# A change to a kernel

A Trainium2 kernel in raw Bass. Each change is traced through the code before it is run; then its result is given, and at the end why.

## The inputs

From the reference program:

~~~python
kernel_name = 'mk_decoder_postln_d4_seqx_r8_7c8a6e'
~~~

The reference program's inputs, by name, type and shape:

~~~text
x: float32 [32, 128, 128]
ctx_512: float32 [32, 77, 64]
L0_attn_Wq: float32 [128, 128]
L0_attn_Wk: float32 [128, 128]
L0_attn_Wv: float32 [128, 128]
L0_attn_Wo: float32 [128, 128]
L0_xattn_Wq: float32 [128, 128]
L0_xattn_bq: float32 [128]
L0_xattn_Wk: float32 [64, 128]
L0_xattn_bk: float32 [128]
L0_xattn_Wv: float32 [64, 128]
L0_xattn_bv: float32 [128]
L0_ffn_Wfc_s: float32 [128, 512]
L0_ffn_bfc_s: float32 [512]
L0_ffn_Wproj_s: float32 [512, 128]
L0_ffn_bproj_s: float32 [128]
L0_ffn_Wr: float32 [128, 8]
L0_ffn_Wfc: float32 [8, 128, 512]
L0_ffn_bfc: float32 [8, 512]
L0_ffn_Wproj: float32 [8, 512, 128]
L0_ffn_bproj: float32 [8, 128]
L1_attn_Wq: float32 [4, 128, 128]
L1_attn_Wk: float32 [4, 128, 128]
L1_attn_Wv: float32 [4, 128, 128]
L1_attn_Wo: float32 [4, 128, 128]
L1_attn_bo: float32 [4, 128]
L1_attn_ln1_g: float32 [4, 128]
L1_attn_ln1_b: float32 [4, 128]
L1_attn_W1: float32 [4, 128, 512]
L1_attn_b1: float32 [4, 512]
L1_attn_W2: float32 [4, 512, 128]
L1_attn_b2: float32 [4, 128]
L1_attn_ln2_g: float32 [4, 128]
L1_attn_ln2_b: float32 [4, 128]
L1_xattn_Wq: float32 [128, 128]
L1_xattn_Wkv: float32 [256, 64]
L1_xattn_Wo: float32 [128, 128]
L1_ffn_gate_w: float32 [8, 128]
L1_ffn_gate_b: float32 [8]
L1_ffn_w0: float32 [8, 256, 128]
L1_ffn_b0: float32 [8, 256]
L1_ffn_w1: float32 [8, 256, 128]
L1_ffn_b1: float32 [8, 256]
L1_ffn_w2: float32 [8, 128, 256]
L1_ffn_b2: float32 [8, 128]
L2_attn_Wq: float32 [128, 128]
L2_attn_bq: float32 [128]
L2_attn_Wk: float32 [128, 128]
L2_attn_bk: float32 [128]
L2_attn_Wv: float32 [128, 128]
L2_attn_bv: float32 [128]
L2_attn_Wo: float32 [128, 128]
L2_attn_bo: float32 [128]
L2_xattn_ln1_g: float32 [128]
L2_xattn_ln1_b: float32 [128]
L2_xattn_ln2_g: float32 [128]
L2_xattn_ln2_b: float32 [128]
L2_xattn_a1_wq: float32 [16, 128, 32]
L2_xattn_a1_wk: float32 [16, 128, 32]
L2_xattn_a1_wv: float32 [16, 128, 32]
L2_xattn_a1_li1_w: float32 [512, 128]
L2_xattn_a1_li1_b: float32 [128]
L2_xattn_a1_lnx_g: float32 [128]
L2_xattn_a1_lnx_b: float32 [128]
L2_xattn_a1_lny_g: float32 [128]
L2_xattn_a1_lny_b: float32 [128]
L2_xattn_a1_ln3_g: float32 [128]
L2_xattn_a1_ln3_b: float32 [128]
L2_xattn_a1_li2_w: float32 [128, 512]
L2_xattn_a1_li2_b: float32 [512]
L2_xattn_a1_li3_w: float32 [512, 128]
L2_xattn_a1_li3_b: float32 [128]
L2_xattn_a2_wq: float32 [16, 128, 32]
L2_xattn_a2_wk: float32 [16, 64, 32]
L2_xattn_a2_wv: float32 [16, 64, 32]
L2_xattn_a2_li1_w: float32 [512, 128]
L2_xattn_a2_li1_b: float32 [128]
L2_xattn_a2_lnx_g: float32 [128]
L2_xattn_a2_lnx_b: float32 [128]
L2_xattn_a2_lny_g: float32 [64]
L2_xattn_a2_lny_b: float32 [64]
L2_xattn_a2_ln3_g: float32 [128]
L2_xattn_a2_ln3_b: float32 [128]
L2_xattn_a2_li2_w: float32 [128, 512]
L2_xattn_a2_li2_b: float32 [512]
L2_xattn_a2_li3_w: float32 [512, 128]
L2_xattn_a2_li3_b: float32 [128]
L2_ffn_weight: float32 [128, 128]
L3_attn_W_q: float32 [128, 128]
L3_attn_b_q: float32 [128]
L3_attn_W_k: float32 [128, 128]
L3_attn_b_k: float32 [128]
L3_attn_W_v: float32 [128, 128]
L3_attn_b_v: float32 [128]
L3_attn_W_o: float32 [128, 128]
L3_attn_b_o: float32 [128]
L3_attn_rel_k_table: float32 [5, 8]
L3_attn_rel_v_table: float32 [5, 8]
L3_xattn_Wq: float32 [128, 128]
L3_xattn_bq: float32 [128]
L3_xattn_Wk: float32 [64, 128]
L3_xattn_bk: float32 [128]
L3_xattn_Wv: float32 [64, 128]
L3_xattn_bv: float32 [128]
L3_ffn_Wq: float32 [128, 128]
L3_ffn_Wk: float32 [128, 128]
L3_ffn_Wv: float32 [128, 128]
L3_ffn_Wo: float32 [128, 128]
L3_ffn_bo: float32 [128]
L3_ffn_Wr: float32 [128, 8]
L3_ffn_We1: float32 [8, 128, 512]
L3_ffn_be1: float32 [8, 512]
L3_ffn_We2: float32 [8, 512, 128]
L3_ffn_be2: float32 [8, 128]
L3_ffn_ln1_g: float32 [128]
L3_ffn_ln1_b: float32 [128]
L3_ffn_ln2_g: float32 [128]
L3_ffn_ln2_b: float32 [128]
~~~

## The kernel

This version passes the check below. Parts that the changes do not touch are left out, as marked.

~~~python
from contextlib import ExitStack
import concourse.bass as bass
from concourse import mybir
F32 = mybir.dt.float32
BF16 = mybir.dt.bfloat16
I32 = mybir.dt.int32
U32 = mybir.dt.uint32
ALU = mybir.AluOpType
ACT = mybir.ActivationFunctionType
AX_X = mybir.AxisListType.X
P = 128
BATCH = 32
CTX_LEN, CTX_DIM = 77, 64
CHAINS = 2
PER = 4
GROUP = CHAINS * PER
GROUPS = BATCH // GROUP
TOK = PER * P
CTOK = PER * CTX_LEN
# ... lines 20 to 38 left out
OUTS = {}
# ... lines 40 to 43 left out
    for lv in ("L0", "L3"):
# ... lines 45 to 52 left out
    for lv in ("L2", "L3"):
# ... lines 54 to 87 left out
def streamed():
# ... lines 89 to 93 left out
    def piece(name, g, freed):
        entries = shared_pieces()[name]
        out.append(dict(name=tagged(name, g), group=g, entries=entries, column=at[name], width=columns(entries)[1],
                        freed=freed, block=None, outs=OUTS.get(name)))
    def blocks_of(name, glu):
        width = columns(expert_entries(glu))[1]
        for b in range(BLOCKS):
            out.append(dict(name=f"{name}_b{b}", group=None, entries=[], column=0, width=width, block=(name, b), outs=None,
                            freed=[("rows", (name, b))]))
    piece("L0_ffn_shared", 0, [("shared", ("L0_ffn", GROUPS - 1, c)) for c in range(CHAINS)])
    blocks_of("L0_ffn", False)
    for g in range(0, GROUPS, 2):
        for i in range(DEPTH):
# ... lines 107 to 117 stand in the diff
    at, out = 0, {}
    for name, n in entries:
        out[name] = (at, n)
        at += n
    return out, at
def tagged(name, g):
    return f"{name}#{g}"
# ... lines 125 to 127 left out
def sequence(part, g):
    seq = []
    X, ctx = f"x{g}", f"ctx{g}"
    def norm(name, src, after, dst, **k):
        seq.append(dict(kind="norm", name=name, src=src, after=after, dst=dst, eps=1e-5, g=None, add=None, behind=None,
                        centred=False) | k)
        return ("normed", name)
    def mha(name, src, after, res, dst, **k):
        seq.append(dict(kind="mha", name=name, src=src, after=after, res=res, dst=dst, D=8, nk=P, mask=None,
                        rope=False, rel=False, kv=None, kv_after=None, bias=False, bo=None, post=False,
                        linear=False, wipes=False, wiped=None) | k)
        return ("residual", name)
    def xattn(name, after):
        seq.append(dict(kind="xattn", name=name, src=X, after=after))
        return ("residual", name)
    def mlp(name, src, after, res, dst, adds, **k):
        seq.append(dict(kind="mlp", name=name, src=src, after=after, res=res, dst=dst, adds=adds) | k)
        return ("residual", name)
    def route(name, base, src, after, **k):
        seq.append(dict(kind="route", name=name, base=base, src=src, after=after, glu=False) | k)
# ... lines 148 to 156 stand in the diff
        e = xattn("L0_xattn", e)
        e = norm("L0_xattn_ln", "u", e, X, centred=True)
        route("L0_route", "L0_ffn", X, e, on="logits")
    elif part == 1:
        e = mha("L1_xattn", X, ("normed", "L1_attn_ln"), X, "u", nk=CTX_LEN, kv=ctx, kv_after=("ctx_loaded", "1"))
# ... lines 162 to 184 stand in the diff
        e = norm("L2_ffn_ln", "u", ("residual", "L2_ffn"), X, centred=True)
        e = mha("L3_attn", X, e, X, "u", mask="far", rel=True, bias=True, bo="L3_attn_bo",
                wiped="L2_a2")
        e = norm("L3_attn_ln", "u", e, X, centred=True)
        e = xattn("L3_xattn", e)
        e = norm("L3_xattn_ln", "u", e, X, centred=True)
        e = mha("L3_ffn", X, e, X, "u", bo="L3_ffn_bo")
        e = norm("L3_ffn_ln1", "u", e, X, g="L3_ffn_ln1", eps=1e-6, centred=True)
        route("L3_route", "L3_ffn", X, e, on="probs")
    else:
        e = combine("L3_combine", X)
        e = norm("L3_ffn_ln2", "u", e, "u", g="L3_ffn_ln2", eps=1e-6, add="y")
        e = norm("L3_ffn_ln", "u", e, X)
    for st in seq:
        st["group"], st["part"] = g, part
        for k in ("name", "behind", "wiped", "W1", "W2"):
# ... lines 201 to 206 left out
MIXTURES = [dict(kind="experts", name="L0_ffn", part=0, route="L0_route", combine="L0_combine", shared=True,
                 act=ACT.Gelu_apprx_tanh, glu=False),
            dict(kind="experts", name="L1_ffn", part=1, route="L1_route", combine="L1_combine", shared=False,
                 act=ACT.Silu, glu=True),
            dict(kind="experts", name="L3_ffn", part=2, route="L3_route", combine="L3_combine", shared=False,
                 act=ACT.Gelu, glu=False)]
# ... lines 213 to 219 stand in the diff
            out.append(dict(kind="layers", name="L1_layers"))
        if part in FLOWS:
            out.append(dict(kind="flow", name=f"flow{part}", flow=part))
        for g in range(GROUPS) if part not in FLOWS else ():
            out += sequence(part, g)
        if part < len(MIXTURES):
# ... lines 226 to 232 stand in the diff
    return [(at, "logits", route)] + [(at + 1 + i, "choose", route) for i in range(pairs)] + \
        [(count, "count", route), (count + 1, "rows", route), (count + 1, "gate", route)] + \
        [(count + i, "number", route) for i in range(4)] + [(count + 4, "divide", route)]
def crossed_steps(name, at):
    return [(at - 3, "x_keys", name), (at - 1, "x_queries", name), (at, "x_scores", name), (at + 1, "x_norm", name),
# ... lines 238 to 242 left out
STEPS = {
# ... lines 244 to 246 left out
    "L2_attn": HEAD + [(13, "squares", "L2_attn_ln"), (14, "variance", "L2_attn_ln"), (15, "squares", "L2_ln1"),
                       (16, "variance", "L2_ln1"), (17, "centre", "L2_a1_lnx"), (18, "variance", "L2_a1_lnx")],
    "L2_a1": WIDE_HEAD + [(13, "centre", "L2_a1_ln3"), (14, "variance", "L2_a1_ln3"), (15, "up", "L2_a1_mlp"),
# ... lines 250 to 282 left out
        for v, (st, c) in enumerate(self.visits):
# ... lines 284 to 299 left out
def segments(seq):
    out, combine, norms, prev = [], None, [], None
    for st in seq:
# ... lines 303 to 305 left out
        if st["kind"] == "combine":
# ... lines 307 to 309 left out
            combine = st
            continue
        out.append(dict(combine=combine, norms=norms, stage=st, prev=prev))
# ... lines 313 to 315 left out
        combine, norms, prev = None, [], st
    out.append(dict(combine=combine, norms=norms, stage=None, prev=prev))
# ... lines 318 to 363 left out
        before = self.tenant.get(i)
# ... lines 365 to 369 left out
def decoder(nc, io, known):
# ... lines 371 to 380 left out
    C = range(CHAINS)
    S = range(PER)
    groups_chains = [(g, c) for g in range(GROUPS) for c in C]
    items = [(c, s) for c in C for s in S]
    with ExitStack() as ctx:
        def sb(name, shape, dt=F32):
            return ctx.enter_context(nc.sbuf_tensor(name, shape, dt))
# ... lines 388 to 409 left out
        mask = {k: sb("mask_" + k, [P, P], BF16) for k in ("causal", "far")}
# ... lines 411 to 418 left out
        centred_biases = ["L2_attn_bo", "L3_attn_bo", "L0_xattn_bv", "L3_xattn_bv", "L3_ffn_bo"]
        centred_biases += [f"L1_{i}_{b}" for i in range(DEPTH) for b in ("bo", "b2")]
        wmean = sb("wmean", [P, len(centred_weights) + 1])
        out_bias = {n: sb("out_bias_" + n, [P, 1]) for n in ("L2_attn", "L3_attn")}
        B = {}
        for n in ("u", "y", "hn", "hn2", "sq", "part", "q", "k", "oL1"):
            B[n] = [sb(f"{n}_{c}", [P, TOK]) for c in C]
        for g in range(GROUPS):
            B[f"x{g}"] = [sb(f"x{g}_{c}", [P, TOK]) for c in C]
# ... lines 428 to 434 stand in the diff
        qT = [B["hn2"][c][0:64, :] for c in C]
        qd = [sb(f"qd{c}", [P, 4 * TOK]) for c in C]
        km = [sb(f"km{c}", [P, PER, 4, P]) for c in C]
        vm = [sb(f"vm{c}", [P, PER, 4, P]) for c in C]
        near = [qd[c][:].rearrange("p (s n) -> p s n", s=PER) for c in C]
# ... lines 440 to 482 left out
        before = sb("before", [P, P], BF16)
# ... lines 484 to 517 left out
        with nc.Block() as block:
# ... lines 519 to 522 left out
            def _(pool):
# ... lines 524 to 533 left out
                for name, back in (("causal", 0), ("far", -2)):
                    keep(mask[name], ALU.is_ge, MASKED, back, -1, 1).then_inc(shaped, 1)
# ... lines 536 to 568 left out
                    nc.vector.tensor_tensor(key_bias["L2_attn"][:, j // 2:j // 2 + 1], W("L2_attn_bk"), W("mask8")[:, j:j + 1],
                                            ALU.mult)
# ... lines 571 to 673 left out
        with nc.Block() as block:
            @block.tensor
            def _(pe):
# ... lines 677 to 679 left out
                def arrived(piece):
                    pe.wait_ge(*have(f"weights{slot_of[piece]}", piece))
# ... lines 682 to 692 left out
                        nc.tensor.matmul(b[:], identb[:], mask["causal"][:].unsqueeze(1).to_broadcast([P, 4, P]),
                                         start=True, stop=True)
# ... lines 695 to 697 left out
                        nc.tensor.matmul(b[:], identb[:], mask["causal"][:].unsqueeze(1).to_broadcast([P, 4, P]),
                                         start=True, stop=True)
# ... lines 700 to 728 left out
                def mha_head(st, c):
# ... lines 730 to 743 left out
                    if D == 32:
                        for t in range(4):
                            b = bank(("q_raw", n, c, t), ("q", (n, c, t)), ring)
                            nc.tensor.matmul(b[:, 0:TOK], W(n + "_wq")[:, t * P:(t + 1) * P], src[:],
                                             start=True, stop=True).then_inc(*made("q_raw", (n, c, t)))
                            b = bank(("k_raw", n, c, t), (k_copied(c), (n, c, t)), ring)
                            nc.tensor.matmul(b[:, 0:PER * nk], W(n + "_wk", rows)[:, t * P:(t + 1) * P],
                                             kv[:], start=True, stop=True).then_inc(*made("k_raw", (n, c, t)))
# ... lines 752 to 777 left out
                    if st["rel"]:
# ... lines 779 to 781 left out
                        pe.wait_ge(*have("near_prod", (n, c)))
# ... lines 783 to 789 left out
                def mha(st, second, then):
# ... lines 791 to 807 left out
                    def scores(t):
# ... lines 809 to 811 left out
                        if s == 0:
# ... lines 813 to 815 left out
                            else:
                                pe.wait_ge(*have("q", (n, c)))
                                pe.wait_ge(*have("k_masked_s", (n, c, J - 2)))
# ... lines 819 to 826 left out
                                    nc.tensor.matmul(b[:, 0:J * nk], identb[:], mask[st["mask"]][:].unsqueeze(1)
                                                     .to_broadcast([P, J, P]), start=True, stop=False)
# ... lines 829 to 953 left out
                                    nc.tensor.matmul(b[:, 0:4 * nk], identb[:], mask[st["mask"]][:].unsqueeze(1)
                                                     .to_broadcast([P, 4, P]), start=True, stop=False)
# ... lines 956 to 960 left out
                                    nc.tensor.matmul(b[:], mask[st["mask"]][:], identb[:].unsqueeze(1)
                                                     .to_broadcast([P, 4, P]), start=True, stop=False, skip_group_check=True)
# ... lines 963 to 1133 left out
                def mlp(st, second, then):
                    n = st["name"]
                    def up(c, m):
                        b = bank(("hid_raw", n, c, m), ("hid", (n, c, m)))
                        nc.tensor.matmul(b[:, 0:TOK], W(st["W1"])[:, m * P:(m + 1) * P], B[st["src"]][c][:],
                                         start=True, stop=True).then_inc(*made("hid_raw", (n, c, m)))
                    arrived(n)
                    pe.wait_ge(*input_of(st["after"], 0))
                    up(0, 0)
                    up(0, 1)
                    step(second)
                    up(0, 2)
                    up(0, 3)
                    warm(4)
                    pe.wait_ge(*input_of(st["after"], 1))
                    for m in range(4):
                        up(1, m)
                    for c in C:
                        b = bank(("proj", n, c), ("acc_taken" if st["adds"] else "residual", (n, c)))
                        for m in range(4):
                            pe.wait_ge(*have("hid", (n, c, m)))
                            ins = nc.tensor.matmul(b[:, 0:TOK], W(st["W2"])[:, m * P:(m + 1) * P], hid[c][:, m, :],
                                                   start=(m == 0), stop=(m == 3))
                            if m == 3:
                                ins.then_inc(*made("proj", (n, c)))
                            if c and m in (1, 3):
                                step(then)
# ... lines 1161 to 1276 left out
                def combine(st, c):
                    n = st["name"]
                    b = bank(("proj", n, c), ("residual", (n, c)), "turned")
                    pe.wait_ge(*have("mixed", (n, c)))
                    for s in S:
                        ins = nc.tensor.transpose(cols(b, s), back[c][:, 0, s, :], ident[:])
                    ins.then_inc(*made("proj", (n, c)))
# ... lines 1284 to 1293 left out
                def layers(st, second, then):
                    drain(second)
                    def scores(n, c, s):
                        if s == 0:
                            pe.wait_ge(*have("q", (n, c)))
                            pe.wait_ge(*have("k_masked_s", (n, c, 0)))
# ... lines 1300 to 1302 left out
                            nc.tensor.matmul(b[:, 0:2 * P], identb[:], mask["causal"][:].unsqueeze(1).to_broadcast([P, 2, P]),
                                             start=True, stop=False)
# ... lines 1305 to 1347 left out
                    def queries_and_keys(g, c, i):
# ... lines 1349 to 1351 left out
                        pe.wait_ge(*have("normed", (tagged(f"L1_{i}_ln1", g), c)))
# ... lines 1353 to 1360 left out
                            ins = nc.tensor.matmul(cols(b, s), cols(B["hn"][c], s), layer_weight(i, g, "Wlin"), start=True,
                                                   stop=True)
# ... lines 1363 to 1367 left out
                            ins = nc.tensor.matmul(cols(b, s), cols(B["hn"][c], s), layer_weight(i, g, "Wv"), start=True,
                                                   stop=True)
# ... lines 1370 to 1383 left out
                    def up(g, c, i):
# ... lines 1385 to 1387 left out
                        pe.wait_ge(*have("normed", (tagged(f"L1_{i}_ln2", g), c)))
                        for m in range(4):
                            b = bank(("hid_raw", n, c, m), ("hid", (n, c, m)), "layer")
                            nc.tensor.matmul(b[:, 0:TOK], layer_weight(i, g, "W1")[:, m * P:(m + 1) * P], B["u"][c][:],
                                             start=True, stop=True).then_inc(*made("hid_raw", (n, c, m)))
# ... lines 1393 to 1397 left out
                            ins = nc.tensor.matmul(b[:, 0:TOK], layer_weight(i, g, "W2")[:, m * P:(m + 1) * P], hid[c][:, m, :],
                                                   start=(m == 0), stop=(m == 3))
# ... lines 1400 to 1436 left out
                def flow(stage, second, then):
# ... lines 1438 to 1440 left out
                    def queries_arrived(st, c):
# ... lines 1442 to 1445 left out
                        else:
                            pe.wait_ge(*have("q", (n, c)))
                            pe.wait_ge(*have("k_masked_s", (n, c, 2)))
# ... lines 1449 to 1462 left out
                                    nc.tensor.matmul(b[:, 0:4 * nk], identb[:], mask[st["mask"]][:].unsqueeze(1)
                                                     .to_broadcast([P, 4, P]), start=True, stop=False)
# ... lines 1465 to 1573 left out
                    def keys(ts, st, c):
                        n, nk, g = st["name"], st["nk"], st["group"]
                        src = source(st, c, "k")
                        if st["D"] == 32:
                            if ts[0] == 0:
                                weights_here(st, c, "_qk")
                            rows = P if st["kv"] == "hn2" else CTX_DIM
                            for t in ts:
                                b = bank(("k_raw", n, c, t), ("k_copy", (n, c, t)), "work")
                                nc.tensor.matmul(b[:, 0:PER * nk], piece_weight(untagged(n)[0], g, "wk")[0:rows, t * P:(t + 1) * P],
                                                 src, start=True, stop=True).then_inc(*made("k_raw", (n, c, t)))
                            return
                        for which in ("k", "ks") if st["rope"] else ("k",):
                            freed = "k" if st["rope"] else "near_prod" if st["rel"] else "k_masked_s"
                            b = bank((which + "_raw", n, c), (freed, (n, c) if freed != "k_masked_s" else (n, c, 2)), "work")
                            nc.tensor.matmul(b[:, 0:PER * nk], weight(st, which), src, start=True, stop=True
                                             ).then_inc(*made(which + "_raw", (n, c)))
                    def queries(ts, st, c):
                        n, g = st["name"], st["group"]
                        src = source(st, c, "q")
                        if st["D"] == 32:
                            for t in ts:
                                b = bank(("q_raw", n, c, t), ("q", (n, c, t)), "work")
                                nc.tensor.matmul(b[:, 0:TOK], piece_weight(untagged(n)[0], g, "wq")[:, t * P:(t + 1) * P],
                                                 src, start=True, stop=True).then_inc(*made("q_raw", (n, c, t)))
                            return
                        for which in ("q", "qs") if st["rope"] else ("q",):
# ... lines 1601 to 1621 left out
                    def diagonals(_, st, c):
                        n = st["name"]
                        b = bank(("diag_raw", n, c), ("diag", (n, c)), "work")
                        pe.wait_ge(*have("near_prod", (n, c)))
# ... lines 1626 to 1658 left out
                    def up(name, st, c):
                        g = st["group"]
                        mlp = stage_of(name, g, "mlp")
                        n = mlp["name"]
                        weights_here(mlp, c, "")
                        pe.wait_ge(*input_of(mlp["after"], c))
# ... lines 1665 to 1683 left out
                    def x_keys(name, st, c):
# ... lines 1685 to 1688 left out
                        nc.tensor.matmul(b[:, 0:CTOK], W(name + "_Wk", CTX_DIM), ctx_g[:], start=True, stop=True
                                         ).then_inc(*made("k_raw", (n, c)))
                        rows_of(None, n, c, ctx_g, W(name + "_Wv", CTX_DIM), CTX_DIM, CTX_LEN, P, "work")
                    def x_queries(name, st, c):
# ... lines 1693 to 1696 left out
                        nc.tensor.matmul(b[:, 0:TOK], W(name + "_Wq"), B[crossed["src"]][c][:], start=True, stop=True
                                         ).then_inc(*made("q_raw", (n, c)))
# ... lines 1699 to 1804 left out
            def _(act):
# ... lines 1806 to 1817 left out
                def inverse_deviation(st, c):
                    n, rows, w = st["name"], st.get("rows", P), st.get("cols", TOK)
                    rs = B["rs"][c][0:rows, 0:w]
                    if st["behind"]:
                        act.wait_ge(*have("normed", (st["behind"], c)))
                    act.wait_ge(*have("variance", (n, c)))
                    nc.scalar.activation(rs, banks.where(("variance", n, c))[0:rows, 0:w], ACT.Ln,
                                         bias=eps[st["eps"]][0:rows], scale=float(P // rows)).then_inc(*made("log_var", (n, c)))
                    act.wait_ge(*have("log_var", (n, c)))
                    nc.scalar.activation(rs, rs, ACT.Exp, scale=-0.5).then_inc(*made("rstd", (n, c)))
                def mha_head(st, c):
                    n, nk, D = st["name"], st["nk"], st["D"]
                    J = per_block(st)
                    if D == 32:
                        for t in range(4):
                            if c == 0:
                                act.wait_ge(*have("k_raw", (n, c, t)))
# ... lines 1835 to 1844 left out
                    for j in range(0, J, 2):
                        out, keys, sel = masked_keys(st, c, j)
                        nc.scalar.activation(out, keys, ACT.Copy, scale=sel).then_inc(*made("k_masked_s", (n, c, j)))
# ... lines 1848 to 1866 left out
                def keyed_mha(st, second, then):
# ... lines 1868 to 1896 left out
                    for t in range(GROUP + 2):
# ... lines 1898 to 1908 left out
                        if t == PER + 1 and untagged(n)[0] == "L3_ffn":
                            g = st["group"]
                            for c in C:
                                act.wait_ge(*input_of(("normed", tagged("L3_xattn_ln", g)), c))
# ... lines 1913 to 1917 left out
                def mha(st, second, then):
# ... lines 1919 to 1986 left out
                def layers(st, second, then):
# ... lines 1988 to 1994 left out
                    def soften(t, n, c, s):
                        for r in range(2):
# ... lines 1997 to 1999 left out
                            for j in range(2):
                                at = 4 * r + j
                                ins = nc.scalar.activation(item_probs[t % 2][:, r, j, :],
                                                           banks.where(("scores", n, c, s, r))[:, j * P:(j + 1) * P], ACT.Exp,
                                                           bias=rowmax[t % 2][:, at:at + 1],
# ... lines 2005 to 2010 left out
                    def deviation(name, c):
# ... lines 2012 to 2014 left out
                        nc.scalar.activation(B["rs"][c][:], banks.where(("variance", name, c))[:, 0:TOK], ACT.Ln,
                                             bias=eps[1e-5][:]).then_inc(*made("log_var", (name, c)))
# ... lines 2017 to 2025 left out
                    def gelus(g, c, i):
                        n = tagged(f"L1_{i}_mlp", g)
                        tables(special[ACT.Gelu])
                        for m in range(4):
                            act.wait_ge(*have("hid_raw", (n, c, m)))
                            nc.scalar.activation(hid[c][:, m, :], banks.where(("hid_raw", n, c, m))[:, 0:TOK], ACT.Gelu,
                                                 bias=W(f"L1_{i}_b1")[:, m:m + 1]).then_inc(*made("hid", (n, c, m)))
# ... lines 2033 to 2109 left out
                def mlp(st, second, then):
                    n = st["name"]
                    drain(second)
                    tables(special[ACT.Gelu])
                    for c in C:
                        for m in range(4):
                            act.wait_ge(*have("hid_raw", (n, c, m)))
                            nc.scalar.activation(hid[c][:, m, :], banks.where(("hid_raw", n, c, m))[:, 0:TOK], ACT.Gelu,
                                                 bias=W(st["b1"])[:, m:m + 1]).then_inc(*made("hid", (n, c, m)))
                    tables(common)
                    step(then)
                    step(then)
# ... lines 2122 to 2200 left out
                def flow(stage, second, then):
# ... lines 2202 to 2227 left out
                    def exps(t, st, c, s, rows):
# ... lines 2229 to 2235 left out
                        for r in rows:
                            act.wait_ge(*have("row_max", (n, c, s, rows[-1] if st["rel"] else r)))
                            for j in range(4):
                                ins = nc.scalar.activation(probs[t % 2][:, r, j, 0:nk],
                                                           banks.where(("scores", n, c, s, r))[:, j * nk:(j + 1) * nk], ACT.Exp,
                                                           bias=rowmax[t % 2][:, 4 * r + j:4 * r + j + 1],
# ... lines 2242 to 2275 left out
                    def keys(ts, st, c):
# ... lines 2277 to 2289 left out
                        for j in range(0, 4, 2):
                            out, picked_by = km[c][:, :, j, 0:nk], W("mask8")[:, j:j + 1]
                            src = raw.rearrange("p (s t) -> p s t", s=PER)
                            if st["bias"]:
                                ins = nc.scalar.activation(out, src, ACT.Identity, scale=picked_by,
                                                           bias=key_bias[untagged(n)[0]][:, j // 2:j // 2 + 1])
# ... lines 2296 to 2329 left out
                    def deviation(norm, st, c):
# ... lines 2331 to 2337 left out
                        nc.scalar.activation(rs, banks.where(("variance", n, c))[0:rows, 0:w], ACT.Ln,
                                             bias=eps[norm["eps"]][0:rows], scale=float(P // rows)
# ... lines 2340 to 2342 left out
                    def gelus(name, st, c):
                        mlp = stage_of(name, st["group"], "mlp")
                        n = mlp["name"]
                        tables(special[ACT.Gelu])
                        for m in range(4):
                            act.wait_ge(*have("hid_raw", (n, c, m)))
                            nc.scalar.activation(hidden[m], banks.where(("hid_raw", n, c, m))[:, 0:TOK], ACT.Gelu,
                                                 bias=W(mlp["b1"])[:, m:m + 1]).then_inc(*made("hid", (n, c, m)))
# ... lines 2351 to 2439 left out
            def _(dve):
# ... lines 2441 to 2455 left out
                        V.tensor_tensor(dst, cen, rs, ALU.mult).then_inc(*made("normed", (n, c)))
# ... lines 2457 to 2462 left out
                        V.tensor_scalar(dst, rs, gain, shift, ALU.mult, ALU.add).then_inc(*made("normed", (n, c)))
# ... lines 2464 to 2470 left out
                        V.tensor_scalar(dst, dst, shift, None, ALU.add).then_inc(*made("normed", (n, c)))
# ... lines 2472 to 2479 left out
                            V.tensor_scalar(q4[c][:, t, :], banks.where(("q_raw", n, c, t))[:, 0:TOK], scale, None,
                                            ALU.mult).then_inc(*made("q", (n, c, t)))
                            if c:
                                dve.wait_ge(*have("k_raw", (n, c, t)))
                                V.tensor_copy(k4[c][:, t, 0:PER * nk], banks.where(("k_raw", n, c, t))[:, 0:PER * nk]
                                              ).then_inc(*made("k_copy_v", (n, c, t)))
# ... lines 2486 to 2534 left out
                        V.tensor_scalar(B["hn"][c][:], raw, rel_col[:, 4:5], None, ALU.add)
                        V.tensor_scalar(B["hn2"][c][:], raw, rel_col[:, 5:6], None, ALU.add).then_inc(*made("vT", (n, c)))
# ... lines 2537 to 2632 left out
                def mha(st, second, then):
# ... lines 2634 to 2756 left out
                    def add_residual(c):
                        b = banks.where(("proj", n, c))[:, 0:TOK]
                        dve.wait_ge(*have("proj", (n, c)))
                        if st["bo"]:
                            bo = out_bias[untagged(n)[0]][:] if untagged(n)[0] in out_bias else W(st["bo"])
# ... lines 2762 to 2839 left out
                        V.tensor_scalar(km[c][0:64, :, 1, :], banks.where(("k_raw", n, c))[0:64, 0:TOK]
                                        .rearrange("p (s t) -> p s t", s=PER), W("mask16", 64)[:, 1:2], None, ALU.mult
                                        ).then_inc(*made("k_masked_v", (n, c, 1)))
# ... lines 2843 to 2886 left out
                        V.scalar_tensor_tensor(stream_of[g, c], banks.where(("proj", n, c))[:, 0:TOK], W(f"L1_{i}_bo"),
                                               layer_input(g, c, i), ALU.add, ALU.add).then_inc(*made("residual", (n, c)))
# ... lines 2889 to 2957 left out
                def mlp(st, second, then):
                    n = st["name"]
                    drain(second)
                    for c in C:
                        b = banks.where(("proj", n, c))[:, 0:TOK]
                        dst = B[st["dst"]][c][:]
                        dve.wait_ge(*have("proj", (n, c)))
                        if not st["adds"]:
                            V.scalar_tensor_tensor(dst, b, W(st["b2"]), B[st["res"]][c][:], ALU.add, ALU.add
                                                   ).then_inc(*made("residual", (n, c)))
                            continue
                        V.scalar_tensor_tensor(part[c][:], b, W(st["b2"]), B[st["res"]][c][:], ALU.add, ALU.add
                                               ).then_inc(*made("acc_taken", (n, c)))
                        dve.wait_ge(*have("acc_taken", (n, c)))
                        if len(st["adds"]) == 2:
                            link(V.tensor_tensor(part[c][:], part[c][:], B[st["adds"][1]][c][:], ALU.add))
                        V.tensor_tensor(dst, part[c][:], B[st["adds"][0]][c][:], ALU.add).then_inc(*made("residual", (n, c)))
                    step(then)
                    step(then)
# ... lines 2977 to 3203 left out
                def combine(st, c):
                    n, g = st["name"], st["group"]
                    q = g * CHAINS + c
                    dve.wait_ge(*have(f"gathered{c}", (n, c)))
                    for s in S:
                        ins = V.tensor_scalar(back[c][:, 0, s, :], back[c][:, 0, s, :], share[:, q, 0, s:s + 1], None, ALU.mult)
                    link(ins)
                    for s in S:
                        ins = V.scalar_tensor_tensor(back[c][:, 0, s, :], back[c][:, 1, s, :], share[:, q, 1, s:s + 1],
                                                     back[c][:, 0, s, :], ALU.mult, ALU.add)
                    ins.then_inc(*made("mixed", (n, c)))
                    dve.wait_ge(*have("proj", (n, c)))
                    V.tensor_tensor(B["u"][c][:], banks.where(("proj", n, c))[:, 0:TOK], B[st["src"]][c][:], ALU.add
                                    ).then_inc(*made("residual", (n, c)))
# ... lines 3218 to 3224 left out
                def flow(stage, second, then):
# ... lines 3226 to 3318 left out
                            ins = V.tensor_tensor(cols(B[HEADS_OUT[st["part"]]][c], s), t1, by[:, 0, :], ALU.mult)
                        else:
                            ins = V.tensor_tensor(cols(B[HEADS_OUT[st["part"]]][c], s), b[:, 0:P], by[:, 0, :], ALU.mult)
# ... lines 3322 to 3361 left out
                    def queries(ts, st, c):
                        n, scale = st["name"], float(st["D"]) ** -0.5
                        if st["D"] == 32:
                            for t in ts:
                                dve.wait_ge(*have("q_raw", (n, c, t)))
                                V.tensor_scalar(q4[c][:, t, :], banks.where(("q_raw", n, c, t))[:, 0:TOK], scale, None,
                                                ALU.mult).then_inc(*made("q", (n, c, t)))
# ... lines 3369 to 3372 left out
                        dve.wait_ge(*have("q_raw", (n, c)))
# ... lines 3374 to 3379 left out
                    def near_values(ts, st, c):
                        n = st["name"]
                        if st["rel"]:
# ... lines 3383 to 3385 left out
                            V.tensor_scalar(B["hn2"][c][:], raw, rel_col[:, 5:6], None, ALU.add).then_inc(*made("vT", (n, c)))
# ... lines 3387 to 3393 left out
                    def add_residual(_, st, c):
# ... lines 3395 to 3397 left out
                        if st["bo"]:
                            bo = out_bias[untagged(n)[0]][:] if untagged(n)[0] in out_bias else W(st["bo"])
# ... lines 3400 to 3404 left out
                    def apply_norm(norm, st, c):
# ... lines 3406 to 3414 left out
                        if norm["g"] is None:
                            V.tensor_tensor(dst, src, rs, ALU.mult).then_inc(*made("normed", (n, c)))
                            return
                        gain, start = W(norm["g"] + "_g", rows), W(norm["g"] + "_b", rows)
                        if "dst2" in norm:
# ... lines 3420 to 3422 left out
                            V.tensor_scalar(dst, rs, gain, start, ALU.mult, ALU.add).then_inc(*made("normed", (n, c)))
                            return
                        link(V.scalar_tensor_tensor(dst, src, gain, rs, ALU.mult, ALU.mult))
                        V.tensor_scalar(dst, dst, start, None, ALU.add).then_inc(*made("normed", (n, c)))
                    def add_mlp(name, st, c):
                        g = st["group"]
                        mlp = stage_of(name, g, "mlp")
# ... lines 3430 to 3437 left out
                        V.tensor_tensor(spot(mlp["dst"], g, c), z, stream_of[g, c], ALU.add).then_inc(*made("residual", (n, c)))
# ... lines 3439 to 3443 left out
                    def x_keys(name, st, c):
                        n = tagged(name, st["group"])
                        dve.wait_ge(*have("k_raw", (n, c)))
                        V.tensor_scalar(cross_keys[name][c], banks.where(("k_raw", n, c))[:, 0:CTOK], W(name + "_bk"), None,
                                        ALU.add).then_inc(*made("k", (n, c)))
                    def x_queries(name, st, c):
                        n = tagged(name, st["group"])
                        dve.wait_ge(*have("q_raw", (n, c)))
# ... lines 3452 to 3551 left out
            def _(pool):
# ... lines 3553 to 3589 left out
                def mha(st):
                    n = st["name"]
                    if keyed(st) and st["post"]:
                        keep_before(st)
                    if summed_by_pool(st, 0):
                        for t, (c, s) in enumerate(items):
                            last = POOL_SUMS[-1]
                            pool.wait_ge(*have("probs", (n, c, s, last)))
                            if t >= 2:
                                pool.wait_ge(*have("wide", (n, *items[t - 2])))
                            if summed:
                                pool.wait_ge(*have("pool_sum", summed[-1]))
                            summed.append((n, c, s))
                            values, nk = probs[t % 2][:, 0:last + 1, :, :], st["nk"]
                            width = 64 if nk == P else 32
                            total = ptmp[st["D"]][:, 0:last + 1]
                            link(nc.gpsimd.tensor_tensor(total[:, :, :, 0:width], values[:, :, :, 0:width],
                                                         values[:, :, :, width:2 * width], ALU.add))
                            if nk > 2 * width:
                                rest = total[:, :, :, 0:nk - 2 * width]
                                link(nc.gpsimd.tensor_tensor(rest, rest, values[:, :, :, 2 * width:nk], ALU.add))
                            while width > 2:
                                width //= 2
                                link(nc.gpsimd.tensor_tensor(total[:, :, :, 0:width], total[:, :, :, 0:width],
                                                             total[:, :, :, width:2 * width], ALU.add))
                            out = expsum[t % 2][:, 0:4 * (last + 1)].rearrange("p (r j) -> p r j", j=4).unsqueeze(3)
                            nc.gpsimd.tensor_tensor(out, total[:, :, :, 0:1], total[:, :, :, 1:2], ALU.add
                                                    ).then_inc(*made("pool_sum", (n, c, s)))
                    if st["wipes"]:
                        for c in C:
                            pool.wait_ge(*have("attended", (n, c, PER - 1)))
                            nc.gpsimd.memset(vm[c][:], 0.0).then_inc(*made("values_zeroed", (n, c)))
# ... lines 3622 to 3662 left out
            def _(sp):
# ... lines 3664 to 3718 left out
                def take_back(st, g):
                    for c in C:
                        q = g * CHAINS + c
                        if g:
                            sp.wait_ge(*have("proj", (tagged(st["combine"], g - 1), c)))
# ... lines 3724 to 3726 left out
                        sp.dma_start(back[c][:].rearrange("p i s d -> p (i s) d"),
                                     io["pair_rows"][2 * q * TOK:2 * (q + 1) * TOK, :].rearrange("(t p) d -> p t d", p=P)
                                     ).then_inc(*made(f"gathered{c}", (tagged(st["combine"], g), c), 16))
                def kept_back(g):
                    for c in C:
                        if g:
                            sp.wait_ge(*have("normed", (tagged("L3_ffn_ln2", g - 1), c)))
                        sp.wait_ge(*have(f"kept{c}", (g, c)))
                        sp.dma_start(B["y"][c][:], io["kept"][:, (g * CHAINS + c) * TOK:(g * CHAINS + c + 1) * TOK]
# ... lines 3736 to 3743 left out
                for g in range(1, GROUPS):
                    load(g)
                load_outs(0)
                load_outs(1)
                keep_outs(0)
                keep_outs(1)
                load_outs(2)
                load_outs(3)
# ... lines 3752 to 3763 stand in the diff
                        sp.wait_ge(*have("listed", st["name"]))
                        last = tagged(st["route"], GROUPS - 1)
                    if p["name"] == tagged("L1_0", 0):
                        for h in range(2):
                            sp.wait_ge(*have(f"outs_kept{h}", DEPTH - 2 + h))
                    load_weights(i, p)
                    for use in contexts.get(p["name"], ()):
# ... lines 3771 to 3784 left out
                for g in range(GROUPS):
# ... lines 3786 to 3788 left out
                    for c in C:
                        sp.wait_ge(*have("normed", (tagged("L3_ffn_ln", g), c)))
                        sp.dma_start(io["out"][:, g * GROUP * P + c * TOK:g * GROUP * P + (c + 1) * TOK], B[f"x{g}"][c][:]
                                     ).then_inc(*made(f"stored{c}", (g, c), 16))
                for c in C:
                    sp.wait_ge(*have(f"stored{c}", (GROUPS - 1, c)))
# ... lines 3795 to 3936 left out
~~~

## The check

Each version is built for the chip and then run in the instruction-level simulator with its race detector on. The run must end, and the outputs must be finite and agree with the reference within bounds. A version can fail by a data race, a semaphore race, a deadlock, NaN or inf, wrong values, a read of memory that it has not written, or a refusal by the build. The simulator fills memory that was never written with NaN and refuses most reads of bytes that still belong to an earlier tile. The race detector takes semaphore waits and drains, with what follows from them, as order. Queue order serves between TensorE's matmuls and transposes, except in the row-tile case below; on another engine it does not order a compute instruction's write after an earlier compute instruction's read, whatever the distance. It also counts as data races, when nothing orders them, two engines on one PSUM bank and 32-partition quadrant, reads included; two matmuls from different row tiles of one tiling mode into one bank and quadrant; and two Pool instructions in which different Q7 cores both read or both write the same 16 partitions, the cores being counted from each operand's start partition. A wait on an engine's compute instruction covers its earlier compute instructions. Most reads of SBUF or PSUM bytes last written under another tensor's name are refused, padding included.

## Change 1, to the kernel above

~~~diff
--- before.py
+++ after.py
@@ -107,11 +107,12 @@
             for part in (f"L1_{i}", f"L1_{i}_mlp"):
                 piece(part, g, [("proj", (tagged(part, h), c)) for h in (g, g + 1) for c in range(CHAINS)])
     blocks_of("L1_ffn", True)
-    for g in range(GROUPS):
+    for g in range(0, GROUPS, 2):
         for a in ("L2_a1", "L2_a2"):
-            piece(a + "_qk", g, [("k_raw", (tagged(a, g), c, PER - 1)) for c in range(CHAINS)])
-            piece(a + "_vo", g, [("proj", (tagged(a, g), c)) for c in range(CHAINS)])
-            piece(a + "_mlp", g, [("proj", (tagged(a + "_mlp", g), c)) for c in range(CHAINS)])
+            lanes = [(h, c) for h in (g, g + 1) for c in range(CHAINS)]
+            piece(a + "_qk", g, [("q_raw", (tagged(a, h), c, PER - 1)) for h, c in lanes])
+            piece(a + "_vo", g, [("proj", (tagged(a, h), c)) for h, c in lanes])
+            piece(a + "_mlp", g, [("proj", (tagged(a + "_mlp", h), c)) for h, c in lanes])
     blocks_of("L3_ffn", False)
     return out
 def columns(entries):
@@ -148,9 +149,10 @@
     def combine(name, src):
         seq.append(dict(kind="combine", name=name, src=src))
         return ("residual", name)
-    if part == "mixed 0":
-        e = combine("L0_combine", X)
-        e = norm("L0_ffn_ln", "u", e, X)
+    if part in ("mixed 0", "mixed 1"):
+        lv = "L" + part[-1]
+        e = combine(lv + "_combine", X)
+        e = norm(lv + "_ffn_ln", "u", e, X)
     elif part == 0:
         e = mha("L0_attn", X, ("x_loaded", ""), X, "u", mask="causal", rope=True)
         e = norm("L0_attn_ln", "u", e, X)
@@ -162,23 +164,21 @@
         e = norm("L1_xattn_ln", "u", e, X, centred=True)
         route("L1_route", "L1_ffn", X, e, on="logits", glu=True)
     elif part == 2:
-        e = combine("L1_combine", X)
-        e = norm("L1_ffn_ln", "u", e, X)
-        e = mha("L2_attn", X, e, X, "u", mask="causal", bias=True, bo="L2_attn_bo")
+        e = mha("L2_attn", X, ("normed", "L1_ffn_ln"), X, "u", mask="causal", bias=True, bo="L2_attn_bo")
         e = norm("L2_attn_ln", "u", e, X, centred=True)
         e = norm("L2_ln1", X, e, "y", g="L2_ln1", centred=True)
         e = norm("L2_a1_lnx", "y", e, "hn", g="L2_a1_lnx", g2="L2_a1_lny", dst2="hn2")
         e = mha("L2_a1", "hn", e, "y", "z", D=32, kv="hn2", kv_after=e, post=True, bo="L2_a1_li1_b")
-        e = norm("L2_a1_ln3", "z", e, "hn", g="L2_a1_ln3")
-        e = mlp("L2_a1_mlp", "hn", e, "z", "y", ["y"], W1="L2_a1_li2", b1="L2_a1_li2_b", W2="L2_a1_li3",
+        e = norm("L2_a1_ln3", "z", e, "u", g="L2_a1_ln3")
+        e = mlp("L2_a1_mlp", "u", e, "z", "y", ["y"], W1="L2_a1_li2", b1="L2_a1_li2_b", W2="L2_a1_li3",
                 b2="L2_a1_li3_b")
         e = norm("L2_ln2", "y", e, "y", g="L2_ln2")
         e = norm("L2_a2_lnx", "y", e, "hn", g="L2_a2_lnx")
         c = norm("L2_a2_lny", ctx, ("ctx_loaded", "2"), "yc", g="L2_a2_lny", rows=CTX_DIM, cols=CTOK,
                  behind="L2_a2_lnx")
         e = mha("L2_a2", "hn", e, "y", "z", D=32, nk=CTX_LEN, kv="yc", kv_after=c, bo="L2_a2_li1_b", wipes=True)
-        e = norm("L2_a2_ln3", "z", e, "hn", g="L2_a2_ln3")
-        e = mlp("L2_a2_mlp", "hn", e, "z", "u", ["y", X], W1="L2_a2_li2", b1="L2_a2_li2_b", W2="L2_a2_li3",
+        e = norm("L2_a2_ln3", "z", e, "u", g="L2_a2_ln3")
+        e = mlp("L2_a2_mlp", "u", e, "z", "u", ["y", X], W1="L2_a2_li2", b1="L2_a2_li2_b", W2="L2_a2_li3",
                 b2="L2_a2_li3_b")
         e = norm("L2_xattn_ln", "u", e, X)
         seq.append(dict(kind="linear", name="L2_ffn", src=X, after=e))
@@ -213,7 +213,7 @@
 def whole():
     out = []
     for part in range(len(MIXTURES) + 1):
-        if part in (1,):
+        if part in (1, 2):
             for g in range(GROUPS):
                 out += sequence(f"mixed {part - 1}", g)
         if part == 1:
@@ -226,7 +226,7 @@
             out.append(MIXTURES[part])
     return out
 LANES = 2 * CHAINS
-FLOWS = (0, 1,)
+FLOWS = (0, 1, 2,)
 PART_OF = {"L0_attn": 0, "L1_xattn": 1, "L2_attn": 2, "L2_a1": 2, "L2_a2": 2, "L3_attn": 2, "L3_ffn": 2}
 def routing_steps(route, at, pairs):
     count = at + 1 + pairs
@@ -428,7 +428,7 @@
             B[f"ctx{g}"] = B[f"ctx{g - 2}"] if g >= 2 else [sb(f"ctx{g}_{c}", [CTX_DIM, CTOK]) for c in C]
         B["z"] = B["oL1"]
         tern_neg = B["u"][0][:, 0:P]
-        B["yc"] = [B["z"][c][0:CTX_DIM, 0:CTOK] for c in C]
+        B["yc"] = [B["hn2"][c][0:CTX_DIM, 0:CTOK] for c in C]
         B["rs"] = part = B["part"]
         B["o"] = B["q"]
         silu = [(B["hn"][c], B["hn2"][c]) for c in C]
@@ -3752,12 +3752,9 @@
                 keep_outs(2)
                 keep_outs(3)
                 contexts = {tagged("L0_ffn_shared", 0): (2, 3, 4, 5), tagged("L1_3_mlp", GROUPS - 2): (6, 7, 8, 9)}
-                for g in range(2):
-                    contexts[tagged("L2_a2_vo", g + 1)] = (2 * GROUPS + g + 2,)
+                contexts[tagged("L2_a2_mlp", 0)] = (2 * GROUPS + 2, 2 * GROUPS + 3)
                 returns = {tagged("L1_1_mlp", 0): [(MIXTURES[0], g) for g in range(GROUPS)],
-                           tagged("L2_a2_qk", 0): [(MIXTURES[1], 0)]}
-                for g in range(1, GROUPS):
-                    returns[tagged("L2_a2_vo", g - 1)] = [(MIXTURES[1], g)]
+                           tagged("L2_a2_qk", 0): [(MIXTURES[1], g) for g in range(GROUPS)]}
                 for i, p in enumerate(stream):
                     if p["block"] and p["block"][1] == 0:
                         st = next(st for st in MIXTURES if st["name"] == p["block"][0])
~~~

### Trace

1. The hunks, in order.
   - `streamed()`: the `L2_a1`/`L2_a2` pieces are made for g = 0, 2 only. `freed` spans groups g and g+1, and `_qk` is freed by `q_raw` instead of `k_raw`.
   - `sequence`, first hunk: a `"mixed 1"` part holds `L1_combine` and `L1_ffn_ln`.
   - `sequence`, part 2: these two stages leave it. `L2_attn` waits on `("normed", "L1_ffn_ln")`. Both `ln3` norms and both mlp inputs go from `hn` to `u`.
   - `whole()`: the mixed sequences are emitted before part 2 as well.
   - `FLOWS` gains 2.
   - `B["yc"]` moves from `z` to `hn2`, rows 0:64, columns 0:308.
   - SP: the context loads and `take_back` move to other pieces.

2. Piece counts. `BATCH = 32` and `GROUP = 2*4 = 8`, so `GROUPS = 4`. The loop gives g = 0 and 2, six pieces each: `L2_a1_qk#0, _vo#0, _mlp#0, L2_a2_qk#0, _vo#0, _mlp#0`, then the same with #2. There were 24 pieces and now there are 12. For g = 0, `lanes` is (0,0),(0,1),(1,0),(1,1); for g = 2 it is (2,0),(2,1),(3,0),(3,1). No index reaches group 4.

3. Do the release keys exist? `queries` in the flow makes `made("q_raw", (n, c, t))` with n tagged and t over 0..3, while the piece waits for `(tagged(a, h), c, PER - 1)` with PER - 1 = 3. These match. `proj` is made under `(n, c)` in the older stages; the flow's own maker of `proj` is in lines left out.

4. Does `q_raw` release `_qk` before the key matmuls have read `wk`? Both are TensorE instructions, and the Trainium skill states in its TensorE page that matmuls start and complete in program order, so the later issued of the two covers the other. In `mha_head` queries precede keys, which is why `k_raw` was right there. In the flow, `crossed_steps` prints `(at - 3, "x_keys", name), (at - 1, "x_queries", name)`: keys come first. The matching `HEAD` entries for `keys` and `queries` are left out. If they have the same order, the new release is the later one, and the change of key fits the move to the flow.

5. Does an odd group find its weights? Group 1 has no piece named `L2_a1_qk#1` any more. The flow uses `piece_weight(untagged(n)[0], g, "wk")`, passing the stem and g separately, where the old head used `W(n + "_wk", rows)`. The layers stage does the same through `layer_weight(i, g, ...)` for pieces that already exist only for even g. The body of `piece_weight` is left out, but the call form does not depend on a tagged odd name. `up` calls `weights_here(mlp, c, "")` and does not print a `W(st["W1"])`.

6. Combine for L1. `("mixed 0", "mixed 1")` with `lv = "L" + part[-1]` gives `"L0"` and `"L1"`. `whole()` at part 2 calls `sequence("mixed 1", g)` for g = 0..3, after the part 1 mixture was appended, since mixtures are appended at the end of each trip. `L1_ffn_ln` writes X, and `L2_attn` names that norm as its `after`. Tags come from the same `st["group"]` loop. The producer exists under the awaited name.

7. SP order around the combine. `take_back` for groups 0..3 now hangs on `L2_a2_qk#0`. Group 1's call waits for `("proj", L1_combine#0)`, group 2's for group 1's, and so on; each is issued by `combine` on TensorE after `mixed`, which needs only `gathered`. Could one of these need a weight piece SP has not loaded? The mixed sequence reads `back`, `share` and X and no streamed piece. Pieces before `L2_a2_qk#0` are `L2_a1_qk#0, _vo#0, _mlp#0`, exactly as before the change, so their slot releases do not newly depend on the combine. No cycle appears.

8. Contexts. `contexts["L2_a2_mlp#0"]` is (10, 11): contexts 2 and 3 of the third use, into the buffers of groups 0 and 1. Uses 8 and 9 arrive at `L1_3_mlp#2`. A load of 10 must follow `L3_xattn`'s `v_raw` of group 0, and 11 that of group 1; SP blocks there. Does either group's `L3_xattn` need a later piece? The flow for groups 0 and 1 uses only #0 pieces, all loaded by then, so SP is released. The printed key names a surviving piece; the removed keys `L2_a2_vo#1` and `#2` would have been used for single groups.

9. The `u` source. `L2_a1_ln3` reads `z` and writes `u`; the earlier content of `u` is the `L2_attn` residual, which `L2_attn_ln` turned into X. `L2_ln1` reads X, so `u` is dead there. For `L2_a2` the mlp reads `u` and then writes the residual into `u`; its residual is after `proj`, hence after every `up` read. Across lanes `u[c]` serves groups g and g+1; the order of the four lanes' visits is in the left-out lines of `STEPS` and `visits`, with `spot(mlp["dst"], g, c)` choosing a lane's place.

10. The `yc` move. `yc` is now a slice of `hn2[c]`, which holds the `L2_a1_lnx` second output read as `kv="hn2"`. Within a lane, `L2_a1` keys and values finish before `z` and `ln3`, and the context norm comes after those, so the lane's own reads are over. The slice keeps the tensor's name, and 308 columns are under 512. Keys read `rows = CTX_DIM` since kv is `"yc"`, i.e. rows 0:64, all written by the norm. Is lane (g+1, c) still reading `hn2[c]` as `L2_a1` input when lane (g, c) writes `yc`? If all four lanes visit `L2_a1` before lane 0 visits `L2_a2`, the last `L2_a1` key reads lie close to the first `yc` write for lanes 2 and 3. The deciding wait is in left-out lines. The move off `z` fits lanes that still hold live `z` there. No printed access shows a conflict.

11. Flow tables. `PART_OF` already has `L2_attn`, `L2_a1`, `L2_a2`, `L3_attn`, `L3_ffn` as part 2; `STEPS` prints `L2_attn` and `L2_a1` rows with `L2_a1_lnx`, `L2_a1_ln3`, `L2_a1_mlp`; `keys` and `queries` treat D = 32, `rel` and `bias`. These branches had no user with `FLOWS = (0, 1,)`, and the names agree with the diff's.

12. Weighing. Keys, tags, piece order, contexts and returns close on printed lines. The riskiest new access is the `L2_a2_lny` write of `yc` into `hn2[c]`, shared by two lanes; within a lane the step order closes it, and the cross-lane order is unseen. The forecast is a pass, with a data race on the lane-shared buffers as the leading alternative.

Verdict before the run: it passes the check (chance of passing: 63 in 100).

### Result

The version failed with a data race.

~~~text
PsumBankConflict: PSUM bank conflict (core 0): PE WRITE(bank7) and the earlier Activation READ(bank7) both use PSUM bank 7, partitions 0-31, and nothing orders them: the earlier instruction is Activation instruction #3421 and engine PE is only synchronized with Activation instructions through #3419.
Prior Instruction I-37448 : ACT Activation out=[dt.float32@km1_set+256:[[2048, 128], [512, 4], [1, 128]]] in=[dt.float32@bank7_set:[[512, 128], [1, 512]], dt.float32@tcol_set+7:[[8, 128], [1, 1]], dt.float32@small_set+4372:[[4709, 128], [1, 1]], 0] func=ActivationFunctionType.Identity  update:S[k_masked_s]++1
Current Instruction I-18969 :  PE Matmult wait:S[squared]>=150 out=[dt.float32@bank7_set:[[512, 128], [1, 512]]] in=[dt.float32@sq_1_set:[[512, 128], [1, 512]], dt.float32@average_set:[[128, 128], [1, 128]]] start_tensor_calc=True stop_tensor_calc=True tile_size=(128, 128) tile_position=(0, 0)  update:S[variance]++1
~~~

## Trying a fix

PE's `variance` matmul (I-18969) writes bank7 while the Activation that fills `km1_set+256`, `km[1]` at j = 2, may still read `bank7_set`. The Activation is #3421; PE is ordered only through #3419. That read is the flow's ACT `keys`, `Identity` branch; column 7 of `tcol` is likely `L3_attn`'s bias. `FLOWS` gaining 2 sends `L3_attn`, which sets both `rel` and `bias`, into PE's flow `keys`. There `rel` makes `near_prod` free the bank, and nothing printed orders that after `k_masked_s` at 2. A repair must cover both readers. Freeing by `k_masked_s` would expose the near product. `near_prod` needs the query, likely on DVE, so a wait in DVE's `queries` makes the existing release cover both. No other printed release depends on `rel`.

~~~diff
--- before.py
+++ after.py
@@ -3362,4 +3362,6 @@
                     def queries(ts, st, c):
                         n, scale = st["name"], float(st["D"]) ** -0.5
+                        if st["rel"]:
+                            dve.wait_ge(*have("k_masked_s", (n, c, 2)))
                         if st["D"] == 32:
                             for t in ts:
~~~

With the wait, `q` and likely everything built from it, `near_prod` included, follow ACT's last read of `k_raw`, so the bank's next PE write is ordered behind that read through DVE. The new risk is a cycle if ACT reaches `keys` only after a later DVE step; keys likely come first in the unseen `HEAD`, which speaks against it. A second fault in the newly used flow branches, for instance over `hn2`, weighs about as much. Chance of passing: 62 in 100.

The patched version deadlocked.

~~~text
DeadlockException: Deadlock detected!
simulate(): machine quiescent with 15 timeline(s) still parked — deadlock:
  Core 0: DVE waits for ACT, ACT waits for DVE.
  Core 0: DVE is stuck at I-49710 (EventSemaphore, just before kernel.py:3378): k_masked_s (Sem132) is 52 and must be >= 53. ACT I-37291 (Activation, kernel.py:2294) would add 1, but comes 1 instruction after I-37290, where ACT is stuck; 19 more instructions would add to it.
  Core 0: ACT is stuck at I-37290 (Activation, kernel.py:2294): near_prod (Sem158) is 0 and must be >= 1. DVE I-49728 (TensorScalarPtr, kernel.py:3360) would add 1, but comes 11 instructions after I-49710, where DVE is stuck; 7 more instructions would add to it.
  Core 0
~~~

### A second try, on top of the first

The first patch mistook the order. DVE's new wait, I-49710, needs `k_masked_s` at 53, from ACT's I-37291. ACT stands one instruction earlier, at I-37290, which needs `near_prod` at 1, from DVE's I-49728, 11 instructions behind that wait: a cycle. The run thereby shows that ACT's flow `keys` already follows `near_prod` under `rel`. So `k_masked_s` at 2 comes after the near product as well as after ACT's own read, while `near_prod`, the release PE's `keys` uses, comes before the read of `bank7`. The bank conflict's cause, a release too early, stands. A repair must withdraw the DVE wait and free the key bank by the later event. PE's `keys` is the place; DVE's other reads of that bank likely come before `near_prod` too.

~~~diff
--- before.py
+++ after.py
@@ -1585,5 +1585,5 @@
                             return
                         for which in ("k", "ks") if st["rope"] else ("k",):
-                            freed = "k" if st["rope"] else "near_prod" if st["rel"] else "k_masked_s"
+                            freed = "k" if st["rope"] else "k_masked_s"
                             b = bank((which + "_raw", n, c), (freed, (n, c) if freed != "k_masked_s" else (n, c, 2)), "work")
                             nc.tensor.matmul(b[:, 0:PER * nk], weight(st, which), src, start=True, stop=True
@@ -3362,6 +3362,4 @@
                     def queries(ts, st, c):
                         n, scale = st["name"], float(st["D"]) ** -0.5
-                        if st["rel"]:
-                            dve.wait_ge(*have("k_masked_s", (n, c, 2)))
                         if st["D"] == 32:
                             for t in ts:
~~~

The bank's next writer now waits for ACT's last `k_raw` read, which itself follows `near_prod`, so both readers are covered and the DVE cycle is gone. The existing expression already supplies the index `(n, c, 2)`. What remains is a `variance` on PE held until ACT reaches `keys`, a possible cycle if ACT needs that result first, and faults in later parts of the flow that the bank conflict hid. Chance of passing: 73 in 100.

The patched version passed the check.

The pass confirms that `k_masked_s` at 2 is a sufficient release; the patch cures the fault and keeps the change. The patched version was not run on a chip. The first cause's "Freeing by `k_masked_s` would expose the near product" is false: ACT's read waits for `near_prod`. That DVE's other reads come earlier remains a guess at left-out lines.

## Why change 1 failed

The deciding rule is that two engines on one PSUM bank and quadrant need an order, reads included. It comes from the message and the Trainium skill's PSUM page, which says that the hardware does not arbitrate: overlap raises `PSUM_COLLISION` and spoils reads. A matmul that came first would overwrite the keys, so a chip is exposed. Before the change, `L3_attn` went through `mha_head`, whose release is left out.

The trace in hindsight. Step 11 went wrong. It noted that the flow's `rel` and `bias` branches had had no user, then closed because "the names agree with the diff's". A matching name says nothing about when a bank is free. No step visited the printed line that sets `freed` in PE's flow `keys`, nor set it against ACT's printed `for j in range(0, 4, 2)`. The case without `rel` named exactly the j = 2 read. What the printed lines did not show is that ACT's read waits for `near_prod`; the run of the first patch brought that out.

Step 12 was wrong to rank `yc` in `hn2[c]` as the riskiest new access, and it weighed no PSUM bank: that access is unchanged in the patched version and raised no report there. The recount of 12 pieces from 24, and contexts 10 and 11, holds.

To carry over. When a change sends a stage through a branch that had no user, list every engine's accesses to each PSUM bank there and check that the release key covers every one, rather than only that the key exists.
